# A change to a kernel

A Trainium2 kernel in raw Bass. Each change is traced through the code before it is run; then its result is given, and at the end why.

## The inputs

From the reference program:

~~~python
kernel_name = 'mk_lm_tower_d2_tok_ids512_r4_9b88ed'
~~~

The reference program's inputs, by name, type and shape:

~~~text
x: int32 [4, 512]
L0_tok_token_emb: float32 [128, 128]
L0_tok_time_lin_w: float32 [64]
L0_tok_time_lin_b: float32 [64]
L0_tok_time_w: float32 [64]
L0_tok_time_b: float32 [64]
L0_tok_vel_w1: float32 [64]
L0_tok_vel_b1: float32 [64]
L0_tok_vel_w2: float32 [128, 64]
L0_tok_vel_b2: float32 [128]
L0_tok_vel_ln_g: float32 [128]
L0_tok_vel_ln_b: float32 [128]
L0_tok_dur_lin_w: float32 [64]
L0_tok_dur_lin_b: float32 [64]
L0_tok_dur_w: float32 [64]
L0_tok_dur_b: float32 [64]
L0_attn_Wq: float32 [1024, 128]
L0_attn_Wk: float32 [1024, 128]
L0_attn_Wv: float32 [1024, 128]
L0_attn_Wu: float32 [128, 1024]
L0_ffn_gfc1_w: float32 [128, 128]
L0_ffn_gfc1_b: float32 [128]
L0_ffn_gfc2_w: float32 [8, 128]
L0_ffn_gfc2_b: float32 [8]
L0_ffn_W1: float32 [512, 128]
L0_ffn_b1: float32 [512]
L0_ffn_W2: float32 [128, 512]
L0_ffn_b2: float32 [128]
L0_ffn_ln_g: float32 [128]
L0_ffn_ln_b: float32 [128]
L0_ffn_tv_W1: float32 [8, 512, 128]
L0_ffn_tv_b1: float32 [8, 512]
L0_ffn_tv_W2: float32 [8, 128, 512]
L0_ffn_tv_b2: float32 [8, 128]
L0_ffn_tv_ln_g: float32 [8, 128]
L0_ffn_tv_ln_b: float32 [8, 128]
L1_attn_w_q: float32 [128, 512]
L1_attn_w_k: float32 [128, 512]
L1_attn_w_v: float32 [128, 512]
L1_attn_w_out: float32 [512, 128]
L1_attn_b_out: float32 [128]
L1_ffn_w1: float32 [64, 128, 256]
L1_ffn_b1: float32 [64, 256]
L1_ffn_w2: float32 [64, 256, 128]
L1_ffn_b2: float32 [64, 128]
L1_ffn_router_w: float32 [128, 64]
L1_ffn_router_b: float32 [64]
~~~

## The kernel

This version passes the check below. Parts that the changes do not touch are left out, as marked.

~~~python
import math
import concourse.bass as bass
from concourse import mybir
from contextlib import ExitStack
F32 = mybir.dt.float32
F32R = mybir.dt.float32r
BF16 = mybir.dt.bfloat16
I32 = mybir.dt.int32
ALU = mybir.AluOpType
ACT = mybir.ActivationFunctionType
AX = mybir.AxisListType
B, S, D = 4, 512, 128
T = B * S
NC = T // 512
H = 8
DH1 = 64
F0 = 512
E0 = 8
E, HF, TOPK = 64, 256, 42
DROP = E - TOPK
PADS = -DROP % 8
VC = 6
LN_EPS = 1e-5
LAG = 3
PW = 256
P0 = 4 * F0 // 2 + 5
C_ID, C_ONES, C_MASK = 0, 128, 256
C_IDX, C_POS, C_POW, C_INC, C_VN, C_TN = 384, 390, 392, 424, 456, 496
C_ALL = 498
R_LW, R_LB, R_W, R_B, R_B2, R_G, R_BETA, R_ALL = 0, 128, 256, 384, 512, 640, 768, 896
K_VW1, K_VB1, K_GB1, K_LNG, K_LNB, K_TVG, K_TVB, K_BOUT, K_ALL = 0, 1, 2, 3, 4, 5, 13, 21, 22
def vocabulary_tower(nc, tok, consts, rows, cols, emb, vel_w2t, a0, gfc1t, gfc2t, gfc2b, ffn, a1, rw, rb, ew, eb2,
                     comb_dram, out):
    ctx = ExitStack()
    with ctx:
        def sb(name, shape, dt):
            return ctx.enter_context(nc.sbuf_tensor(name, shape, dt))
        def sem(name):
            return ctx.enter_context(nc.semaphore(name))
        HT = sb("residual", [128, T], F32)
        XN = sb("normed", [128, T], F32)
        XHI = sb("normed_hi", [128, T], F32R)
        XLO = sb("normed_lo", [128, T], F32R)
        CS = sb("constants", [128, C_ALL], F32)
        RW_ = sb("row_params", [128, R_ALL], F32)
        CP = sb("col_params", [128, K_ALL], F32)
        V2T = sb("vel_w2t", [64, 128], F32)
        IDB = sb("ident_bf16", [128, 128], BF16)
        MKB = sb("mask_bf16", [128, 128], BF16)
        FA = sb("arena_f32", [128, 21568], F32)
        RA = sb("arena_f32r", [128, 17408], F32R)
        SM = sb("small", [128, 256], F32)
        def fa(at, n):
            return FA[:, at:at + n]
        def ra(at, n):
            return RA[:, at:at + n]
# ... lines 57 to 59 left out
        SQ = [fa(512 * i, 512) for i in range(NC)]
        TOKI = fa(2048, 2048).bitcast(I32)
        DIST = fa(2048, 2048)
        TOKF = fa(4096, 2048)
        TAB = fa(19501, 768)
        PH = fa(20269, 384)
        KQ = fa(20653, 384)
        VE = fa(21037, 128)
        VH = fa(21165, 40)
        VSQ = fa(21205, 128)
        THI, TLO = ra(0, 768), ra(768, 768)
        OH = [ra(at, 2048) for at in (11264, 13312, 11264, 13312, 9216, 15360)]
        PB = [fa(2048 + 2048 * i, 2048).rearrange("p (i t) -> p i t", i=4) for i in range(2)]
        WL = fa(6144, 4096).rearrange("p (w c) -> p w c", w=4)
        XTM = ra(0, 4096)
        MN = ra(4096, 4096)
        XTB = ra(8192, 1024)
        QHI = [ra(11264 + 1024 * i, 512) for i in range(2)]
        QLO = [ra(11776 + 1024 * i, 512) for i in range(2)]
        PTHI = [ra(13312 + 1024 * i, 512) for i in range(2)]
        PTLO = [ra(13824 + 1024 * i, 512) for i in range(2)]
        OHI = [ra(15360 + 1024 * i, 512) for i in range(2)]
        OLO = [ra(15872 + 1024 * i, 512) for i in range(2)]
        NMAX = SM[:, 0:8]
        DEN = SM[:, 8:16]
        RDEN = SM[:, 16:24]
        TV = fa(10240, 9 * P0).rearrange("p (e c) -> p e c", e=9)
        WM = [fa(2048 + P0 * i, P0) for i in range(2)]
# ... lines 88 to 91 left out
        GMB = fa(20669, 128)
        G1HI, G1LO = ra(0, 128), ra(128, 128)
        WSP = [ra(11264 + 2048 * i, 2048) for i in range(2)]
        H1HI = [ra(at, 512) for at in (15360, 16384, 1024, 2048)]
        H1LO = [ra(at, 512) for at in (15872, 16896, 1536, 2560)]
        UP = [0, 1, 6, 7]
        DG = [fa(7172 + 1024 * i, 1024) for i in range(2)]
        GS = SM[:, 24:28]
        G = SM[:, 32:64].rearrange("p (b e) -> p b e", b=B)
        LNG, LNB = SM[:, 64:65], SM[:, 65:66]
        WRAW = [fa(6144 + 514 * i, 514) for i in range(2)]
        HG = [fa(2048 + 1024 * i, 1024) for i in range(4)]
        CB = [fa(10240 + 2048 * i, 2048) for i in range(2)]
        CT = FA[0:E, 14336:14336 + T]
        LG = fa(16384, 1024).rearrange("p (c e) -> p c e", c=16)
        PR = fa(17408, 1024).rearrange("p (c e) -> p c e", c=16)
        CW = fa(18432, 1024).rearrange("p (c e) -> p c e", c=16)
        KP = fa(19456, 1024).rearrange("p (c e) -> p c e", c=16)
        LW = fa(20480, 16 * (E + PADS)).rearrange("p (c e) -> p c e", c=16)
        RWT = fa(9220, E)
        RBT = fa(9284, E)
        EB2 = FA[0:E, 9348:9348 + 128]
        HHI = [ra(1024 * i, 1024) for i in range(2)]
        HLO = [ra(2048 + 1024 * i, 1024) for i in range(2)]
        WHI = [ra(4096 + 1024 * i, 512) for i in range(2)]
        WLO = [ra(4608 + 1024 * i, 512) for i in range(2)]
        V8 = [SM[:, 184 + 8 * j:192 + 8 * j] for j in range(4)]
        RS16 = SM[:, 80:96]
        MX16 = SM[:, 96:112]
        RP16 = SM[:, 112:128]
        NRP16 = SM[:, 216:232]
        D16 = SM[:, 128:144]
        EPS = SM[:, 144:145]
        ONE = CS[:, C_POW:C_POW + 1]
        TN = CS[:, C_TN:C_TN + 2]
        O1, O2, SEM_, SEMC = SM[:, 148:149], SM[:, 149:150], SM[:, 150:151], SM[:, 151:152]
        VM, VV, VS, VR = SM[:, 152:153], SM[:, 153:154], SM[:, 154:155], SM[:, 155:156]
        RSTD = SM[:, 168:184]
        TVS, T16 = SM[:, 156:158], SM[:, 232:248]
        PS = ctx.enter_context(nc.psum_tensor("banks", [128, 8 * 512], F32))
        def bank(i, n=1):
            return PS[:, 512 * i:512 * (i + n)]
        ld = {k: sem("ld_" + k) for k in ("tok", "const", "rows", "a0", "a1", "ffn", "moe")}
        dve_seq = sem("dve_seq")
        names = """tokens onehot onehot_sq onehot_late onehot_used tab_phase tab_sin vel_gelu vel_e vel_sq vel_std emb_tab emb_mm emb_out
            bf_ready eps_ready
            ln_mean ln_xc ln_sq ln_var ln_std ln_rstd ln_bc ln_out ln_src x_hi x_lo
            xt_mm xt_hi xt_lo mn_mm mn_hi mn_lo
            rden p_pool zero_banks xtb_hi xtb_lo q_mm q_hi q_lo s_mm nmax exp p_done pt_mm pt_hi pt_lo av o_hi o_lo y_mm y_add
            gate_w gate_mm gate_sum gate_bc gate_g gates diag mod_pe mod w_hi w_lo h1_mm h1_act h1_lo y0_mm res0 ln_gain offset
            ffn_out logit_mm router dist inv_sum pair comb comb_t comb_s comb_bc comb_b comb_out
            wsplit h_mm gelu scaled hh hl down final out_done""".split()
        s = {k: sem(k) for k in names}
        wld = [sem(f"ld_expert{i}") for i in range(2)]
        cbd = [sem(f"ld_comb{i}") for i in range(2)]
        block = ctx.enter_context(nc.Block())
        def three(pe, o, w_hi, w_lo, x_hi, x_lo, start, stop, **kw):
            pe.matmul(o, w_hi, x_hi, start=start, stop=False, **kw)
            pe.matmul(o, w_hi, x_lo, start=False, stop=False, **kw)
            return pe.matmul(o, w_lo, x_hi, start=False, stop=stop, **kw)
        def bchunk(t, c):
            return t[:, 512 * c:512 * (c + 1)]
        ORDER = [[3, 2, 1, 0], [0, 1, 2, 3]]
        SBANK = [0, 1, 2, 5]
        def seen(layer, c):
            return 128 * (c + 1) if layer == 0 else 512
        def first_query(layer, j):
            return 128 * j if layer == 0 else 0
        def pair_bank(layer, h):
            return bank((4 if layer == 0 else 0) + h // 2)[:, 256 * (h % 2):256 * (h % 2) + 256]
        @block.sync
        def _(sp):
            sp.dma_start(TOKI, tok.partition_broadcast(128)).then_inc(ld["tok"], 16)
            sp.dma_start(CS[:, :], consts).then_inc(ld["const"], 16)
            sp.dma_start(CP[:, :], cols).then_inc(ld["rows"], 16)
            sp.dma_start(RW_[:, :], rows.partition_broadcast(128)).then_inc(ld["rows"], 16)
            sp.dma_start(TAB[:, 0:128], emb).then_inc(ld["rows"], 16)
            sp.dma_start(V2T[:, :], vel_w2t).then_inc(ld["rows"], 16)
            sp.dma_start(WL, a0).then_inc(ld["a0"], 16)
            sp.dma_start(TV, ffn.rearrange("e p c -> p e c")).then_inc(ld["ffn"], 16)
            sp.wait_ge(s["emb_out"], 4)
            sp.dma_start(GF1, gfc1t).then_inc(ld["ffn"], 16)
            sp.dma_start(GF2, gfc2t).then_inc(ld["ffn"], 16)
            sp.dma_start(GF2B, gfc2b.partition_broadcast(128)).then_inc(ld["ffn"], 16)
            sp.wait_ge(s["mn_lo"], H)
            sp.wait_ge(s["mn_hi"], H)
            sp.dma_start(WL[0:DH1], a1).then_inc(ld["a1"], 16)
            sp.wait_ge(s["mn_lo"], 2 * H)
            sp.wait_ge(s["mn_hi"], 2 * H)
            sp.dma_start(RWT, rw).then_inc(ld["moe"], 16)
            sp.dma_start(RBT, rb.partition_broadcast(128)).then_inc(ld["moe"], 16)
            sp.dma_start(EB2, eb2).then_inc(ld["moe"], 16)
            def weights(e, i):
                sp.dma_start(WRAW[i], ew[bass.ds(e, 1), :, :].rearrange("o p c -> (o p) c")).then_inc(wld[i], 16)
            def shares(e, i):
                sp.dma_start(CB[i], comb_dram[bass.ds(e, 1), :].rearrange("o t -> (o t)").partition_broadcast(128))\
                    .then_inc(cbd[i], 16)
            weights(0, 0)
            weights(1, 1)
            sp.wait_ge(s["comb_s"], 4)
            sp.dma_start(comb_dram, CT).then_inc(s["comb_out"], 16)
            sp.wait_ge(s["comb_out"], 16)
            shares(1, 1)
            def expert(e, i):
                sp.wait_ge(s["gelu"], 4 * (e - 1))
                weights(e, i)
                sp.wait_ge(s["scaled"], 4 * (e - 1))
                shares(e, i)
            with sp.Fori(1, E // 2) as pair:
                expert(2 * pair, 0)
                expert(2 * pair + 1, 1)
            sp.wait_ge(s["final"], NC)
            sp.dma_start(out, HT[:, :]).then_inc(s["out_done"], 16)
            sp.wait_ge(s["out_done"], 16)
        @block.gpsimd
        def _(pool):
            def split_x(n):
                for c in range(NC):
                    pool.wait_ge(s["x_hi"], NC * n + c + 1)
                    nc.gpsimd.tensor_tensor(bchunk(XLO, c), bchunk(XN, c), bchunk(XHI, c).bitcast(F32), ALU.subtract)\
                        .then_inc(s["x_lo"], 1)
            def attention(layer):
                w = [seen(layer, c) for c in ORDER[layer]]
                with pool.Fori(0, B) as b:
                    for h in range(H):
                        for c in range(3):
                            i = h % 2
                            pool.wait_ge(s["rden"], 4 * (H * B * layer + H * b + h) + c + 1)
                            nc.gpsimd.tensor_tensor(PB[i][:, c, 0:w[c]], PB[i][:, c, 0:w[c]],
                                                    RDEN[:, 4 * i + c:4 * i + c + 1].to_broadcast([128, w[c]]),
                                                    ALU.mult).then_inc(s["p_pool"], 1)
            def zero_heads():
                nc.gpsimd.memset(XTB.bitcast(F32), 0.0)
                nc.gpsimd.memset(OHI[0].bitcast(F32), 0.0).then_inc(s["o_hi"], 1)
                nc.gpsimd.memset(PB[1][:, 0:3, :], 0.0).then_inc(s["p_pool"], 3)
                nc.gpsimd.memset(PB[1][:, 3, :], 0.0).then_inc(s["p_done"], 1)
            pool.wait_ge(s["emb_mm"], NC)
            zero_heads()
            split_x(0)
            attention(0)
            split_x(1)
            pool.wait_ge(s["ln_gain"], 2)
            for c in range(NC):
                nc.gpsimd.tensor_tensor(bchunk(HT, c), bchunk(HT, c), LNB.to_broadcast([128, 512]), ALU.add)\
                    .then_inc(s["offset"], 1)
            for m in range(4 * B):
                pool.wait_ge(s["h1_act"], m + 1)
                nc.gpsimd.tensor_tensor(H1LO[m % 4], H1F[m % 4], H1HI[m % 4].bitcast(F32), ALU.subtract)\
                    .then_inc(s["h1_lo"], 1)
            pool.wait_ge(s["res0"], B)
            zero_heads()
            split_x(2)
            for c in range(NC):
                nc.gpsimd.tensor_tensor(bchunk(HT, c), bchunk(HT, c),
                                        CP[:, K_BOUT:K_BOUT + 1].to_broadcast([128, 512]), ALU.add)\
                    .then_inc(s["offset"], 1)
            attention(1)
            split_x(3)
            def split_weights(e, i):
                pool.wait_ge(wld[i], 8 * (e - i) + 16)
                nc.gpsimd.tensor_tensor(WHI[i], WRAW[i][:, 0:512], ONE.to_broadcast([128, 512]), ALU.mult)\
                    .then_inc(s["pair"], 1)
                pool.wait_ge(s["pair"], e + 1)
                nc.gpsimd.tensor_tensor(WLO[i], WRAW[i][:, 0:512], WHI[i].bitcast(F32), ALU.subtract)\
                    .then_inc(s["wsplit"], 1)
            for e in range(2):
                split_weights(e, e)
            with pool.Fori(1, E // 2) as pair:
                for i in range(2):
                    pool.wait_ge(s["down"], 4 * (2 * pair + i) - 4)
                    split_weights(2 * pair + i, i)
        @block.scalar
        def _(act):
            A = nc.scalar.activation
            def head_matrices(layer):
                scale = 1 / math.sqrt(D) if layer == 0 else 1 / math.sqrt(DH1)
                for h in range(0, H, 2):
                    act.wait_ge(s["mn_mm"], H * layer + h + 2)
                    for g in (h, h + 1):
                        m = pair_bank(layer, g)
                        A(MN[:, 512 * g:512 * g + 128], m[:, 0:128], ACT.Copy, scale=scale)
                        A(MN[:, 512 * g + 256:512 * g + 384], m[:, 128:256], ACT.Copy).then_inc(s["mn_hi"], 1)
            act.wait_ge(ld["tok"], 16)
            A(TOKF, TOKI, ACT.Relu).then_inc(s["tokens"], 1)
            act.wait_ge(ld["rows"], 64)
            act.wait_ge(ld["const"], 16)
            A(VH[0:64], CS[0:64, C_VN:C_VN + 40], ACT.Gelu, bias=CP[0:64, K_VB1:K_VB1 + 1],
              scale=CP[0:64, K_VW1:K_VW1 + 1]).then_inc(s["vel_gelu"], 1)
            def onehot(k):
                if k > 4:
                    act.wait_ge(s["onehot_late"], k - 4)
                A(DIST, TOKF, ACT.Square, bias=CS[:, C_IDX + k:C_IDX + k + 1], scale=-1.0).then_inc(s["onehot_sq"], 1)
                act.wait_ge(s["onehot_sq"], k - 3)
                A(OH[k], DIST, ACT.Relu, bias=ONE, scale=-1.0).then_inc(s["onehot_late"], 1)
            act.wait_ge(s["tokens"], 1)
            onehot(4)
# ... lines 288 to 296 left out
            for c in range(NC):
                act.wait_ge(s["emb_mm"], c + 1)
                A(bchunk(HT, c), bank(c), ACT.Copy).then_inc(s["emb_out"], 1)
            def norm(n, split=None):
                def square(c):
                    act.wait_ge(s["ln_xc"], NC * n + c + 1)
                    A(SQ[c], bchunk(XN, c), ACT.Square).then_inc(s["ln_sq"], 1)
                def root(c):
                    act.wait_ge(s["ln_var"], NC * n + c + 1)
                    A(RSTD[:, 4 * c:4 * c + 4], bank(4 + c)[:, 0:4], ACT.Sqrt, bias=EPS)\
                        .then_inc(s["ln_std"], 1)
# ... lines 308 to 311 left out
                root(NC - 1)
                if split is not None:
                    for c in range(NC):
                        act.wait_ge(s["ln_out"], NC * n + c + 1)
                        A(bchunk(XHI, c), bchunk(XN, c), ACT.Copy).then_inc(s["x_hi"], 1)
            def tokens_out(layer):
                for c in range(NC):
                    act.wait_ge(s["xt_mm"], NC * layer + c + 1)
                    A(XTM[:, 1024 * c:1024 * c + 512], bank(4 + c), ACT.Copy).then_inc(s["xt_hi"], 1)
            def attention(layer):
                w = [seen(layer, c) for c in ORDER[layer]]
                lo = [first_query(layer, j) for j in ORDER[layer]]
                def query(n, i):
                    act.wait_ge(s["q_mm"], n)
                    A(QHI[i], bank(0), ACT.Copy).then_inc(s["q_hi"], 1)
                query((H * B + 1) * layer + 1, 0)
                tokens_out(layer)
                def step(b, h, first, second):
                    i, v = h % 2, H * b + h
                    one, two = H * B * layer + v, (H * B + 1) * layer + v
                    def part(j):
                        act.wait_ge(s["pt_mm"], 4 * two + j + 1)
                        if j >= 2:
                            act.wait_ge(s["av"], 4 * two + j - 1)
                        A(PTHI[j % 2][:, lo[j]:512], bank(3 + j % 2)[:, lo[j]:512], ACT.Copy).then_inc(s["pt_hi"], 1)
                    def exps(c):
                        act.wait_ge(s["nmax"], 4 * one + c + 1)
                        A(PB[i][:, c, 0:w[c]], bank(SBANK[c])[:, 0:w[c]], ACT.Exp, bias=NMAX[:, 4 * i + c:4 * i + c + 1],
                          accum_out=DEN[:, 4 * i + c:4 * i + c + 1]).then_inc(s["exp"], 1)
                    if second:
                        part(0)
                        part(1)
                    if first:
                        exps(0)
                        exps(1)
                    if second:
                        part(2)
                    if first:
                        exps(2)
                    if second:
                        part(3)
                    if first:
                        query(two + 2, 1 - i)
                    if first:
                        exps(3)
                    if second:
                        act.wait_ge(s["av"], 4 * two + 4)
                        A(OHI[1 - i], bank(6), ACT.Copy).then_inc(s["o_hi"], 1)
                    if first and h == 0:
                        A(XTB[:, 0:512], XTM.bitcast(F32)[:, bass.ds(1024 * b, 512)], ACT.Copy).then_inc(s["xtb_hi"], 1)
                A(SM[:, 146:147], EPS, ACT.Exp)
                with act.Fori(0, B) as b:
                    for h in range(H):
                        step(b, h, True, True)
                step(B, 0, False, True)
                step(B, 1, False, False)
# ... lines 368 to 377 left out
            def diagonals(b):
                act.wait_ge(s["gates"], b + 1)
                for e in range(E0):
                    ins = A(DG[b % 2][:, 128 * e:128 * (e + 1)], ident, ACT.Identity, scale=G[:, b, e:e + 1])
                ins.then_inc(s["diag"], 1)
# ... lines 383 to 417 left out
            def hi_part(m, k):
                act.wait_ge(s["scaled"], m + 1)
                if not isinstance(m, int) or m >= 2:
                    act.wait_ge(s["down"], m - 1)
                A(HHI[k % 2], HG[k % 4], ACT.Copy).then_inc(s["hh"], 1)
            for k in range(4):
                act.wait_ge(s["h_mm"], k + 1)
                A(HG[k % 4], bank(4 + 2 * (k % 2), 2), ACT.Gelu, bias=WRAW[0][:, 512 + k // 2:513 + k // 2])\
                    .then_inc(s["gelu"], 1)
            for c in range(NC):
                act.wait_ge(s["comb_t"], c + 1)
# ... lines 429 to 434 left out
            def expert(e, i):
                for k in range(4):
                    m = 4 * e + k
                    act.wait_ge(s["h_mm"], m + 1)
                    act.wait_ge(s["hl"], m - 3)
                    g = A(HG[k % 4], bank(4 + 2 * (k % 2), 2), ACT.Gelu, bias=WRAW[i][:, 512 + k // 2:513 + k // 2])
                    g.then_inc(s["gelu"], 1)
                    hi_part(m - 1, k + 3)
            expert(1, 1)
            with act.Fori(1, E // 2) as pair:
                expert(2 * pair, 0)
                expert(2 * pair + 1, 1)
            hi_part(4 * E - 1, 3)
        @block.vector
        def _(dve):
            V = nc.vector
            seq = [0]
            def link(ins):
                seq[0] += 1
                ins.then_inc(dve_seq, 1)
                dve.wait_ge(dve_seq, seq[0])
            def head_matrices(layer):
                scale = 1 / math.sqrt(D) if layer == 0 else 1 / math.sqrt(DH1)
                for h in range(0, H, 2):
                    dve.wait_ge(s["mn_hi"], H * layer + h + 2)
                    for g in (h, h + 1):
                        m = pair_bank(layer, g)
                        V.scalar_tensor_tensor(MN[:, 512 * g + 128:512 * g + 256], m[:, 0:128], scale,
                                               MN[:, 512 * g:512 * g + 128].bitcast(F32), ALU.mult, ALU.subtract)
                        V.tensor_tensor(MN[:, 512 * g + 384:512 * g + 512], m[:, 128:256],
                                        MN[:, 512 * g + 256:512 * g + 384].bitcast(F32), ALU.subtract)\
                            .then_inc(s["mn_lo"], 1)
            V.memset(EPS, LN_EPS).then_inc(s["eps_ready"], 1)
# ... lines 468 to 470 left out
            def onehot(k):
                if k >= 2:
                    dve.wait_ge(s["onehot_used"], k - 1)
                V.tensor_scalar(OH[k], TOKF, CS[:, C_IDX + k:C_IDX + k + 1], None, ALU.is_equal)\
                    .then_inc(s["onehot"], 1)
# ... lines 476 to 481 left out
            for kind in range(2):
                for j in range(2):
                    o = 64 * kind
                    V.scalar_tensor_tensor(tab[:, 1 + 2 * kind + j, 0:64], RW_[:, R_LW + o:R_LW + o + 64], TN[:, j:j + 1],
                                           RW_[:, R_LB + o:R_LB + o + 64], ALU.mult, ALU.add)
                    V.scalar_tensor_tensor(PH[:, 128 * kind + 64 * j:128 * kind + 64 * j + 64],
                                           RW_[:, R_W + o:R_W + o + 64], TN[:, j:j + 1],
                                           RW_[:, R_B + o:R_B + o + 64], ALU.mult, ALU.add)
            p0 = pos[:, 0:1]
            link(V.tensor_scalar(O1, p0, 12.0, None, ALU.is_ge))
            link(V.scalar_tensor_tensor(O2, p0, 24.0, O1, ALU.is_ge, ALU.add))
            link(V.scalar_tensor_tensor(SEM_, O2, -12.0, p0, ALU.mult, ALU.add))
            link(V.tensor_scalar(SEMC, SEM_, math.pi / 6.0, None, ALU.mult))
            pn = PH[:, 256:384].rearrange("p (i a b) -> p i a b", a=2, b=2)
            kn = KQ[:, 256:384].rearrange("p (i a b) -> p i a b", a=2, b=2)
            for b_ in range(2):
                V.tensor_scalar(pn[:, :, 0, b_], CS[:, C_POW:C_POW + 32], O2, None, ALU.mult)
                last = V.tensor_scalar(pn[:, :, 1, b_], CS[:, C_INC:C_INC + 32], SEMC, None, ALU.mult)
            link(last)
            link(V.tensor_scalar(KQ, PH, 1 / (2 * math.pi), None, ALU.mult))
# ... lines 502 to 511 left out
            link(V.reduce_sum(VM[0:40], ve, AX.X))
            link(V.tensor_scalar(VM[0:40], VM[0:40], 1.0 / D, None, ALU.mult))
            link(V.tensor_scalar(ve, ve, VM[0:40], None, ALU.subtract))
            link(V.tensor_tensor(VSQ[0:40], ve, ve, ALU.mult))
            link(V.reduce_sum(VR[0:40], VSQ[0:40], AX.X))
            V.tensor_scalar(VV[0:40], VR[0:40], 1.0 / D, None, ALU.mult).then_inc(s["vel_sq"], 1)
            dve.wait_ge(s["vel_std"], 1)
            link(V.reciprocal(VS[0:40], VS[0:40]))
            link(V.tensor_scalar(ve, ve, VS[0:40], None, ALU.mult))
            link(V.tensor_tensor(ve, ve, RW_[0:40, R_G:R_G + 128], ALU.mult))
            dve.wait_ge(s["tab_sin"], 2)
            link(V.tensor_tensor(tab[32:40, 5, :], ve[32:40], RW_[32:40, R_BETA:R_BETA + 128], ALU.add))
            link(V.tensor_copy(THI, TAB))
            V.tensor_tensor(TLO, TAB, THI.bitcast(F32), ALU.subtract).then_inc(s["emb_tab"], 1)
            onehot(2)
            onehot(3)
            head_matrices(0)
            def norm(n, src, gain=None):
                def center(c):
                    dve.wait_ge(s["ln_mean"], NC * n + c + 1)
                    V.tensor_tensor(bchunk(XN, c), bchunk(src, c), bank(c), ALU.subtract).then_inc(s["ln_xc"], 1)
                def invert(c):
                    dve.wait_ge(s["ln_std"], NC * n + c + 1)
                    V.reciprocal(RSTD[:, 4 * c:4 * c + 4], RSTD[:, 4 * c:4 * c + 4]).then_inc(s["ln_rstd"], 1)
                def scale(c):
                    dve.wait_ge(s["ln_bc"], NC * n + c + 1)
                    if gain is None:
                        ins = V.tensor_tensor(bchunk(XN, c), bchunk(XN, c), bank(c), ALU.mult)
                    else:
                        ins = V.scalar_tensor_tensor(bchunk(XN, c), bchunk(XN, c), gain, bank(c), ALU.mult, ALU.mult)
                    ins.then_inc(s["ln_out"], 1)
                for c in range(NC):
# ... lines 544 to 549 left out
            def tokens_out(layer):
                for c in range(NC):
                    dve.wait_ge(s["xt_hi"], NC * layer + c + 1)
                    V.tensor_tensor(XTM[:, 1024 * c + 512:1024 * (c + 1)], bank(4 + c),
                                    XTM[:, 1024 * c:1024 * c + 512].bitcast(F32), ALU.subtract).then_inc(s["xt_lo"], 1)
            def attention(layer):
                w = [seen(layer, c) for c in ORDER[layer]]
                lo = [first_query(layer, j) for j in ORDER[layer]]
                def query(n, i):
                    dve.wait_ge(s["q_hi"], n)
                    V.tensor_tensor(QLO[i], bank(0), QHI[i].bitcast(F32), ALU.subtract).then_inc(s["q_lo"], 1)
                query((H * B + 1) * layer + 1, 0)
                tokens_out(layer)
                dve.wait_ge(s["zero_banks"], layer + 1)
                def step(b, h, first, second):
                    i, v = h % 2, H * b + h
                    one, two = H * B * layer + v, (H * B + 1) * layer + v
                    def part(j):
                        dve.wait_ge(s["pt_hi"], 4 * two + j + 1)
                        V.tensor_tensor(PTLO[j % 2][:, lo[j]:512], bank(3 + j % 2)[:, lo[j]:512],
                                        PTHI[j % 2][:, lo[j]:512].bitcast(F32), ALU.subtract).then_inc(s["pt_lo"], 1)
                    def top(c):
                        dve.wait_ge(s["s_mm"], 4 * one + c + 1)
                        V.tensor_reduce(NMAX[:, 4 * i + c:4 * i + c + 1], bank(SBANK[c])[:, 0:w[c]], AX.X, ALU.max,
                                        negate=True).then_inc(s["nmax"], 1)
                    def over(c):
                        col = slice(4 * i + c, 4 * i + c + 1)
                        dve.wait_ge(s["exp"], 4 * one + c + 1)
                        V.reciprocal(RDEN[:, col], DEN[:, col]).then_inc(s["rden"], 1)
                    dve.wait_ge(s["o_hi"], (H * B + 2) * layer + v + 1)
                    V.tensor_tensor(OLO[i], bank(6), OHI[i].bitcast(F32), ALU.subtract).then_inc(s["o_lo"], 1)
                    if first:
                        top(0)
# ... lines 583 to 586 left out
                    if h == 1:
                        at = bass.ds(512 * ((b + B - 1) % B), 512) if not isinstance(b, int) else slice(1536, 2048)
                        dve.wait_ge(s["y_mm"], (B + 1) * layer + b + 1)
                        if layer == 1:
                            dve.wait_ge(s["offset"], 2 * NC)
                        V.tensor_tensor(HT[:, at], bank(7), HT[:, at], ALU.add).then_inc(s["y_add"], 1)
                    if first:
                        over(0)
# ... lines 595 to 602 left out
                    if first:
# ... lines 604 to 607 left out
                        V.tensor_scalar(PB[i][:, 3, 0:w[3]], PB[i][:, 3, 0:w[3]], RDEN[:, 4 * i + 3:4 * i + 4], None,
                                        ALU.mult).then_inc(s["p_done"], 1)
                    if first and h == 0:
                        dve.wait_ge(s["av"], 4 * two + 4)
# ... lines 612 to 617 left out
                step(B, 1, False, False)
            norm(0, HT)
            attention(0)
            norm(1, HT)
            head_matrices(1)
            for k, (col, base, o) in enumerate(((K_TVG, K_LNG, LNG), (K_TVB, K_LNB, LNB))):
                T8 = T16[:, 8 * k:8 * k + 8]
                link(V.tensor_scalar(T8, CP[:, col:col + E0], CP[:, base:base + 1], None, ALU.subtract))
                link(V.reduce_sum(TVS[:, k:k + 1], T8, AX.X))
                V.scalar_tensor_tensor(o, TVS[:, k:k + 1], 0.03, CP[:, base:base + 1], ALU.mult, ALU.add)\
                    .then_inc(s["ln_gain"], 1)
            dve.wait_ge(s["gate_w"], 1)
            V.tensor_tensor(G1LO, GF1, G1HI.bitcast(F32), ALU.subtract).then_inc(s["gate_w"], 1)
            def gates(b):
                dve.wait_ge(s["gate_sum"], b + 1)
                if b:
                    dve.wait_ge(s["gate_g"], b)
                V.tensor_scalar(GMB, GS[:, b:b + 1].to_broadcast([128, 128]), 1.0 / S, None, ALU.mult)\
                    .then_inc(s["gate_bc"], 1)
                dve.wait_ge(s["gate_g"], b + 1)
                V.tensor_tensor(G[:, b, :], bank(0)[:, 8 * b:8 * b + 8], GF2B, ALU.add).then_inc(s["gates"], 1)
            def modulate(b):
                if b >= 2:
                    dve.wait_ge(s["res0"], b - 1)
                    dve.wait_ge(s["h1_act"], 4 * (b - 1))
                dve.wait_ge(s["gates"], b + 1)
                w = WM[b % 2][:, PW:P0]
                for e in range(E0):
                    ins = V.scalar_tensor_tensor(w, TV[:, 1 + e, PW:P0], G[:, b, e:e + 1],
                                                 TV[:, 0, PW:P0] if e == 0 else w, ALU.mult, ALU.add)
                    if e < E0 - 1:
                        link(ins)
                ins.then_inc(s["mod"], 1)
            def finish(b):
                dve.wait_ge(s["y0_mm"], 4 * (b + 1))
                V.scalar_tensor_tensor(bchunk(XN, b), bank(2 + b % 2), WM[b % 2][:, 1028:1029], bchunk(XN, b),
                                       ALU.add, ALU.add).then_inc(s["res0"], 1)
            gates(0)
            for b in range(B):
# ... lines 657 to 661 left out
                V.tensor_tensor(WSP[b % 2][:, 1024:1024 + PW], bank(4 + b % 2)[:, 0:PW], WSP[b % 2][:, 0:PW].bitcast(F32),
                                ALU.subtract)
                V.tensor_tensor(WSP[b % 2][:, 1024 + PW:2048], WM[b % 2][:, PW:1024],
                                WSP[b % 2][:, PW:1024].bitcast(F32), ALU.subtract).then_inc(s["w_lo"], 1)
                if b >= 1:
                    finish(b - 1)
            finish(B - 1)
            norm(2, XN, LNG)
            for c in range(NC):
                dve.wait_ge(s["ln_out"], NC * 2 + c + 1)
                dve.wait_ge(s["offset"], c + 1)
                ins = V.tensor_tensor(bchunk(HT, c), bchunk(HT, c), bchunk(XN, c), ALU.add)
                ins.then_inc(s["ffn_out"], 1)
            norm(3, HT)
            attention(1)
            norm(4, HT)
            dve.wait_ge(s["logit_mm"], 1)
            dve.wait_ge(ld["moe"], 48)
            def over(x):
                return x.unsqueeze(2).to_broadcast([128, 16, E])
            V.memset(LW[:, :, E:E + PADS], 1e30)
            link(V.tensor_tensor(LG, bank(4, 2).rearrange("p (c e) -> p c e", c=16),
                                 RBT.unsqueeze(1).to_broadcast([128, 16, E]), ALU.add))
            link(V.tensor_reduce(MX16, LG, AX.X, ALU.max))
            link(V.tensor_tensor(LG, LG, over(MX16), ALU.subtract))
            V.tensor_scalar(LG, LG, -87.33654, None, ALU.max).then_inc(s["router"], 1)
            dve.wait_ge(s["router"], 1)
            link(V.tensor_scalar(LW[:, :, 0:E], LG, -1.0, None, ALU.mult))
            free = [0]
            def drop(q):
# ... lines 692 to 703 left out
            def share(q):
                cw, col = CW[:, 4 * q:4 * q + 4, :], slice(4 * q, 4 * q + 4)
                dve.wait_ge(dve_seq, seq[0])
                dve.wait_ge(s["dist"], q + 2)
                link(V.scalar_tensor_tensor(cw, LW[:, 4 * q:4 * q + 4, 0:E], 0.0, cw, ALU.is_ge, ALU.mult))
                link(V.reduce_sum(D16[:, col], cw, AX.X))
                link(V.reciprocal(D16[:, col], D16[:, col]))
                V.tensor_tensor(cw, cw, D16[:, col].unsqueeze(2).to_broadcast([128, 4, E]), ALU.mult)\
                    .then_inc(s["comb"], 1)
            drop(0)
            drop(1)
            dve.wait_ge(s["dist"], 1)
            link(V.reciprocal(RP16, RS16))
            V.tensor_scalar(NRP16, RP16, -1.0, None, ALU.mult).then_inc(s["inv_sum"], 1)
            drop(2)
            share(0)
# ... lines 720 to 722 left out
            share(3)
            def lo_part(m, k):
                dve.wait_ge(s["hh"], m + 1)
                V.tensor_tensor(HLO[k % 2], HG[k % 4], HHI[k % 2].bitcast(F32), ALU.subtract).then_inc(s["hl"], 1)
            def weigh(m, k, i):
                dve.wait_ge(s["gelu"], m + 1)
                V.tensor_tensor(HG[k % 4], HG[k % 4], CB[i][:, 1024 * (k % 2):1024 * (k % 2) + 1024], ALU.mult)\
                    .then_inc(s["scaled"], 1)
            def expert(e, i, first=False):
                for k in range(4):
                    m = 4 * e + k
                    if first and k == 0:
                        dve.wait_ge(s["comb_b"], NC)
                    elif k == 0:
                        dve.wait_ge(cbd[i], 8 * (e + i))
                    weigh(m, k, i)
                    if not (first and k == 0):
                        lo_part(m - 1, k + 3)
            expert(0, 0, True)
            expert(1, 1)
            with dve.Fori(1, E // 2) as pair:
                expert(2 * pair, 0)
                expert(2 * pair + 1, 1)
            lo_part(4 * E - 1, 3)
            dve.wait_ge(s["down"], 4 * E)
            for c in range(NC):
                V.tensor_tensor(bchunk(HT, c), bchunk(HT, c), bank(c), ALU.add).then_inc(s["final"], 1)
        @block.tensor
        def _(pe):
            def head_matrices(layer):
                k = 128 if layer == 0 else DH1
                pe.wait_ge(ld["a0" if layer == 0 else "a1"], 16)
                if layer == 1:
                    pe.wait_ge(s["ln_out"], 2 * NC)
                for h in range(H):
                    hs = slice(128 * h, 128 * (h + 1))
                    m = pair_bank(layer, h)
                    pe.matmul(m[:, 0:128], WL[0:k, 0, hs], WL[0:k, 1, hs], start=True, stop=True)
                    pe.matmul(m[:, 128:256], WL[0:k, 2, hs], WL[0:k, 3, hs], start=True, stop=True)\
                        .then_inc(s["mn_mm"], 1)
            pe.wait_ge(ld["rows"], 64)
            pe.wait_ge(s["vel_gelu"], 1)
            pe.matmul(bank(0)[0:40, 0:128], VH[0:64], V2T[:, :], start=True, stop=True).then_inc(s["vel_e"], 1)
            head_matrices(0)
            pe.wait_ge(s["emb_tab"], 1)
            for k in range(VC):
                if k < 4:
                    pe.wait_ge(s["onehot"], k + 1)
                else:
                    pe.wait_ge(s["onehot_late"], k - 3)
                for c in range(NC):
# ... lines 774 to 781 left out
            def norm(n, src, ready):
                def var(c):
                    pe.wait_ge(s["ln_sq"], NC * n + c + 1)
                    for j in range(4):
                        ins = pe.matmul(bank(4 + c)[:, j:j + 1], SQ[c][:, 128 * j:128 * (j + 1)], mean_w[:, 0:1],
                                        start=True, stop=True)
                    ins.then_inc(s["ln_var"], 1)
                def spread(c):
                    pe.wait_ge(s["ln_rstd"], NC * n + c + 1)
                    for j in range(4):
                        ins = pe.transpose(bank(c)[:, 128 * j:128 * (j + 1)],
                                           RSTD[:, 4 * c + j:4 * c + j + 1].to_broadcast([128, 128]), ident)
                    ins.then_inc(s["ln_bc"], 1)
                if n == 0:
# ... lines 796 to 804 left out
            def tokens_out(layer):
                n = 0 if layer == 0 else 3
                for c in range(NC):
                    pe.wait_ge(s["ln_out"], NC * n + c + 1)
                    for j in range(4):
                        ins = pe.transpose(bank(4 + c)[:, 128 * j:128 * (j + 1)],
                                           XN[:, 512 * c + 128 * j:512 * c + 128 * (j + 1)], ident)
                    ins.then_inc(s["xt_mm"], 1)
            def attention(layer):
                x_lo = NC * (0 if layer == 0 else 2)
                pe.wait_ge(s["x_lo"], x_lo + 1)
                pe.wait_ge(s["mn_lo"], H * (layer + 1))
                def query(b, h):
                    m = MN[:, 512 * h:512 * h + 256]
                    at = bass.ds(512 * b, 512)
                    three(pe, bank(0), m[:, 0:128], m[:, 128:256], XHI[:, at], XLO[:, at], True, True)\
                        .then_inc(s["q_mm"], 1)
# ... lines 822 to 826 left out
                def step(b, h, first, second):
                    i, v = h % 2, H * b + h
                    one, two = H * B * layer + v, (H * B + 1) * layer + v
                    def turn(k):
# ... lines 831 to 833 left out
                        elif k == 0:
                            pe.wait_ge(s["p_pool"], 3 * (one + layer + 1))
                        if k == (3 if layer == 0 else 0):
                            pe.wait_ge(s["p_done"], one + layer + 1)
                        if k >= 2:
                            pe.wait_ge(s["pt_lo"], 4 * two + k - 1)
                        for c in range(j if layer == 0 else 0, 4):
                            ins = pe.transpose(bank(3 + k % 2)[:, 128 * c:128 * (c + 1)],
                                               PB[1 - i][:, ORDER[layer].index(c), 128 * j:128 * (j + 1)], ident)
                        ins.then_inc(s["pt_mm"], 1)
                    def scores(k, hi=True, lo=True):
# ... lines 845 to 850 left out
                        elif h == 0:
                            pe.wait_ge(s["p_done"], one + layer + 1)
                        else:
                            pe.wait_ge(s["exp"], 4 * (one - 1) + k + 1)
                        if k == 1 and hi:
                            pe.wait_ge(s["q_hi"], two + 1)
                        qs = slice(128 * c, 128 * (c + 1))
                        o = bank(SBANK[k])[:, 0:w]
                        xh = XHI[:, bass.ds(512 * b, w)]
# ... lines 860 to 881 left out
                    def project():
                        g = (h - 2) % H
                        pe.wait_ge(s["o_lo"], (H * B + 2) * layer + v + 1)
                        if g == 0:
                            pe.wait_ge(s["y_add"], (B + 1) * layer + b + 1)
                        n = MN[:, 512 * g + 256:512 * g + 512]
                        ins = three(pe, bank(7), n[:, 0:128], n[:, 128:256], OHI[i], OLO[i], g == 0, g == H - 1,
                                    skip_group_check=True)
                        if g == H - 1:
                            ins.then_inc(s["y_mm"], 1)
# ... lines 892 to 906 left out
                    if first:
# ... lines 908 to 910 left out
                        pe.wait_ge(s["exp"], 4 * one + 1)
                        query((b + 1) % B if h == H - 1 else b, (h + 1) % H)
                    if second:
                        mix(2)
# ... lines 915 to 919 left out
                step(B, 1, False, False)
            norm(0, HT, lambda c: pe.wait_ge(s["emb_out"], NC))
            tokens_out(0)
            attention(0)
            norm(1, HT, lambda c: pe.wait_ge(s["y_add"], B + 1))
            head_matrices(1)
            pe.wait_ge(s["gate_w"], 2)
# ... lines 927 to 929 left out
            def gates(b):
                pe.wait_ge(s["gate_bc"], b + 1)
                pe.matmul(bank(0)[:, 8 * b:8 * b + 8], GMB, GF2, start=True, stop=True).then_inc(s["gate_g"], 1)
            gates(0)
            def up(m):
                b, j = m // 4, m % 4
                if j == 0:
                    pe.wait_ge(s["w_lo"], b + 1)
                if m >= 4:
                    pe.wait_ge(s["h1_act"], m - 3)
                w = WSP[b % 2]
                three(pe, bank(UP[j]), w[:, 128 * j:128 * (j + 1)], w[:, 1024 + 128 * j:1024 + 128 * (j + 1)],
                      bchunk(XHI, b), bchunk(XLO, b), True, True).then_inc(s["h1_mm"], 1)
            def down0(m):
                b, j = m // 4, m % 4
                if j == 0 and b >= 2:
                    pe.wait_ge(s["res0"], b - 1)
                pe.wait_ge(s["h1_lo"], m + 1)
                w = WSP[b % 2]
                three(pe, bank(2 + b % 2), w[:, 512 + 128 * j:512 + 128 * (j + 1)],
                      w[:, 1536 + 128 * j:1536 + 128 * (j + 1)], H1HI[j], H1LO[j], j == 0, j == 3)\
                    .then_inc(s["y0_mm"], 1)
            def modulate(b):
                o = bank(4 + b % 2)[:, 0:PW]
                if b < 2:
                    pe.wait_ge(s["gate_sum"], NC)
                else:
                    pe.wait_ge(s["w_lo"], b - 1)
                pe.matmul(o, ident, TV[:, 0, 0:PW], start=True, stop=False)
                pe.wait_ge(s["diag"], b + 1)
                for e in range(E0):
                    ins = pe.matmul(o, DG[b % 2][:, 128 * e:128 * (e + 1)], TV[:, 1 + e, 0:PW], start=False,
                                    stop=e == E0 - 1)
                ins.then_inc(s["mod_pe"], 1)
# ... lines 964 to 973 left out
            norm(2, XN, lambda c: pe.wait_ge(s["res0"], B))
            norm(3, HT, lambda c: pe.wait_ge(s["ffn_out"], c + 1))
            tokens_out(1)
            attention(1)
            norm(4, HT, lambda c: pe.wait_ge(s["y_add"], 2 * (B + 1)))
            pe.wait_ge(ld["moe"], 48)
            for c in range(16):
                if c % 4 == 0:
                    pe.wait_ge(s["ln_out"], 4 * NC + c // 4 + 1)
                ins = pe.matmul(PS[:, 2048 + E * c:2048 + E * (c + 1)], XN[:, 128 * c:128 * (c + 1)], RWT, start=True,
                                stop=True)
            ins.then_inc(s["logit_mm"], 1)
            def rise(m, k, i):
                if not isinstance(m, int) or m >= 2:
                    pe.wait_ge(s["gelu"], m - 1)
                f = slice(128 * (k // 2), 128 * (k // 2 + 1))
                for j in range(2):
                    c = 2 * (k % 2) + j
                    ins = three(pe, bank(4 + 2 * (k % 2) + j), WHI[i][:, f], WLO[i][:, f], bchunk(XHI, c), bchunk(XLO, c),
                                True, True)
                ins.then_inc(s["h_mm"], 1)
            def fall(m, k, i, last=False):
                pe.wait_ge(s["hl"], m + 1)
                f = slice(256 + 128 * (k // 2), 256 + 128 * (k // 2 + 1))
                for j in range(2):
                    c = 2 * (k % 2) + j
                    h = slice(512 * j, 512 * (j + 1))
                    ins = three(pe, bank(c), WHI[i][:, f], WLO[i][:, f], HHI[k % 2][:, h], HLO[k % 2][:, h], False, last,
                                skip_group_check=True)
                ins.then_inc(s["down"], 1)
            def expert(e, i):
                pe.wait_ge(s["wsplit"], e + 1)
                for k in range(4):
                    rise(4 * e + k, k, i)
                    fall(4 * e + k - LAG, (k - LAG) % 4, i if k >= LAG else 1 - i)
            pe.wait_ge(s["x_lo"], 4 * NC)
            pe.wait_ge(s["wsplit"], 1)
            pe.wait_ge(s["router"], 1)
            for k in range(4):
                rise(k, k, 0)
            for c in range(NC):
                pe.wait_ge(s["comb"], c + 1)
                for j in range(4):
                    ins = pe.transpose(bank(c)[0:E, 128 * j:128 * (j + 1)], CW[:, 4 * c + j, :], ident)
                ins.then_inc(s["comb_t"], 1)
                pe.wait_ge(s["gelu"], 3 if c < 2 else 4)
                for j in range(4):
                    ins = pe.transpose(bank(4 + c)[:, 128 * j:128 * (j + 1)],
                                       CW[:, 4 * c + j, 0:1].to_broadcast([128, 128]), ident)
                ins.then_inc(s["comb_bc"], 1)
            for c in range(NC):
                pe.wait_ge(s["comb_s"], c + 1)
                pe.matmul(bank(c), EB2, CT[:, 512 * c:512 * (c + 1)], start=True, stop=False, skip_group_check=True)
            fall(0, 0, 0)
            pe.wait_ge(s["comb_b"], NC)
            expert(1, 1)
            with pe.Fori(1, E // 2) as pair:
                expert(2 * pair, 0)
                expert(2 * pair + 1, 1)
            for m in range(4 * E - LAG, 4 * E):
                fall(m, m % 4, 1, last=m >= 4 * E - 2)
def kernel(**inputs):
    import numpy as np
    import concourse.bacc as bacc
    from concourse.bass_utils import run_bass_kernel_spmd
    x = {k: np.asarray(v) for k, v in inputs.items()}
    f = np.float32
    consts = np.zeros((128, C_ALL), f)
    p = np.arange(128)
    consts[:, C_ID:C_ID + 128] = np.eye(128)
    consts[:, C_ONES:C_ONES + 128] = 1.0 / D
    consts[:, C_MASK:C_MASK + 128] = np.where(p[None, :] <= p[:, None], 0.0, -1e30)
    for k, (first, n) in enumerate(((0, 128), (128, 125), (253, 125), (418, 125), (543, 125), (378, 40))):
        consts[:, C_IDX + k] = np.where(p < n, first + p, -1)
    consts[:, C_POS] = p
    consts[:, C_TN] = p / 250
    consts[:, C_TN + 1] = (125 + p) / 250
    consts[:, C_POW:C_POW + 32] = 0.5 ** np.arange(32)
# ... lines 1052 to 1066 left out
    def by_head(w, n):
        return w.reshape(H, n, -1).transpose(1, 0, 2).reshape(n, -1)
# ... lines 1069 to 1072 left out
    def modulated(w1, w2, b1, b2):
        return np.concatenate([w1.T, w2.T.reshape(4, 128, D).transpose(1, 0, 2).reshape(128, -1),
                               b1.reshape(4, 128).T, b2[:, None]], 1)
# ... lines 1076 to 1089 left out
    args = [nc.dram_tensor("in_" + k, v.shape, mybir.dt.from_np(v.dtype), kind="ExternalInput").ap()
            for k, v in given.items()]
    comb = nc.dram_tensor("comb", (E, T), F32, kind="Internal").ap()
    out = nc.dram_tensor("out", (D, T), F32, kind="ExternalOutput").ap()
# ... lines 1094 to 1097 left out
~~~

## The check

Each version is built for the chip and then run in the instruction-level simulator with its race detector on. The run must end, and the outputs must be finite and agree with the reference within bounds. A version can fail by a data race, a semaphore race, a deadlock, NaN or inf, wrong values, a read of memory that it has not written, or a refusal by the build. The simulator fills memory that was never written with NaN and refuses most reads of bytes that still belong to an earlier tile. The race detector takes semaphore waits and drains, with what follows from them, as order. Queue order serves between TensorE's matmuls and transposes, except in the row-tile case below; on another engine it does not order a compute instruction's write after an earlier compute instruction's read, whatever the distance. It also counts as data races, when nothing orders them, two engines on one PSUM bank and 32-partition quadrant, reads included; two matmuls from different row tiles of one tiling mode into one bank and quadrant; and two Pool instructions in which different Q7 cores both read or both write the same 16 partitions, the cores being counted from each operand's start partition. A wait on an engine's compute instruction covers its earlier compute instructions. Most reads of SBUF or PSUM bytes last written under another tensor's name are refused, padding included.

## Change 1, to the kernel above

~~~diff
--- before.py
+++ after.py
@@ -140,7 +140,7 @@
             rden p_pool zero_banks xtb_hi xtb_lo q_mm q_hi q_lo s_mm nmax exp p_done pt_mm pt_hi pt_lo av o_hi o_lo y_mm y_add
             gate_w gate_mm gate_sum gate_bc gate_g gates diag mod_pe mod w_hi w_lo h1_mm h1_act h1_lo y0_mm res0 ln_gain offset
             ffn_out logit_mm router dist inv_sum pair comb comb_t comb_s comb_bc comb_b comb_out
-            wsplit h_mm gelu scaled hh hl down final out_done""".split()
+            wsplit1 wsplit2 h_mm gelu scaled hh hl down final out_done""".split()
         s = {k: sem(k) for k in names}
         wld = [sem(f"ld_expert{i}") for i in range(2)]
         cbd = [sem(f"ld_comb{i}") for i in range(2)]
@@ -193,16 +193,18 @@
             sp.wait_ge(s["comb_out"], 16)
             shares(1, 1)
             def expert(e, i):
-                sp.wait_ge(s["gelu"], 4 * (e - 1))
+                sp.wait_ge(s["down"], 4 * e - 5)
                 weights(e, i)
                 sp.wait_ge(s["scaled"], 4 * (e - 1))
                 shares(e, i)
             with sp.Fori(1, E // 2) as pair:
                 expert(2 * pair, 0)
                 expert(2 * pair + 1, 1)
-            sp.wait_ge(s["final"], NC)
-            sp.dma_start(out, HT[:, :]).then_inc(s["out_done"], 16)
-            sp.wait_ge(s["out_done"], 16)
+            for half in range(2):
+                sp.wait_ge(s["final"], 2 * half + 2)
+                sp.dma_start(out[:, T // 2 * half:T // 2 * (half + 1)], HT[:, T // 2 * half:T // 2 * (half + 1)])\
+                    .then_inc(s["out_done"], 16)
+            sp.wait_ge(s["out_done"], 32)
         @block.gpsimd
         def _(pool):
             def split_x(n):
@@ -247,19 +249,25 @@
                     .then_inc(s["offset"], 1)
             attention(1)
             split_x(3)
-            def split_weights(e, i):
-                pool.wait_ge(wld[i], 8 * (e - i) + 16)
-                nc.gpsimd.tensor_tensor(WHI[i], WRAW[i][:, 0:512], ONE.to_broadcast([128, 512]), ALU.mult)\
+            def split_weights(e, i, w):
+                c = slice(256 * w, 256 * w + 256)
+                nc.gpsimd.tensor_tensor(WHI[i][:, c], WRAW[i][:, c], ONE.to_broadcast([128, 256]), ALU.mult)\
                     .then_inc(s["pair"], 1)
-                pool.wait_ge(s["pair"], e + 1)
-                nc.gpsimd.tensor_tensor(WLO[i], WRAW[i][:, 0:512], WHI[i].bitcast(F32), ALU.subtract)\
-                    .then_inc(s["wsplit"], 1)
+                pool.wait_ge(s["pair"], 2 * e + w + 1)
+                nc.gpsimd.tensor_tensor(WLO[i][:, c], WRAW[i][:, c], WHI[i][:, c].bitcast(F32), ALU.subtract)\
+                    .then_inc(s["wsplit2" if w else "wsplit1"], 1)
             for e in range(2):
-                split_weights(e, e)
+                pool.wait_ge(wld[e], 16)
+                split_weights(e, e, 0)
+                split_weights(e, e, 1)
             with pool.Fori(1, E // 2) as pair:
                 for i in range(2):
-                    pool.wait_ge(s["down"], 4 * (2 * pair + i) - 4)
-                    split_weights(2 * pair + i, i)
+                    e = 2 * pair + i
+                    pool.wait_ge(wld[i], 8 * (e - i) + 16)
+                    pool.wait_ge(s["h_mm"], 4 * e - 4)
+                    split_weights(e, i, 0)
+                    pool.wait_ge(s["down"], 4 * e - 4)
+                    split_weights(e, i, 1)
         @block.scalar
         def _(act):
             A = nc.scalar.activation
@@ -744,8 +752,8 @@
                 expert(2 * pair, 0)
                 expert(2 * pair + 1, 1)
             lo_part(4 * E - 1, 3)
-            dve.wait_ge(s["down"], 4 * E)
             for c in range(NC):
+                dve.wait_ge(s["down"], 4 * E - 1 + c // 2)
                 V.tensor_tensor(bchunk(HT, c), bchunk(HT, c), bank(c), ALU.add).then_inc(s["final"], 1)
         @block.tensor
         def _(pe):
@@ -1002,12 +1010,14 @@
                                 skip_group_check=True)
                 ins.then_inc(s["down"], 1)
             def expert(e, i):
-                pe.wait_ge(s["wsplit"], e + 1)
+                pe.wait_ge(s["wsplit1"], e + 1)
                 for k in range(4):
+                    if k == LAG:
+                        pe.wait_ge(s["wsplit2"], e + 1)
                     rise(4 * e + k, k, i)
                     fall(4 * e + k - LAG, (k - LAG) % 4, i if k >= LAG else 1 - i)
             pe.wait_ge(s["x_lo"], 4 * NC)
-            pe.wait_ge(s["wsplit"], 1)
+            pe.wait_ge(s["wsplit1"], 1)
             pe.wait_ge(s["router"], 1)
             for k in range(4):
                 rise(k, k, 0)
@@ -1024,6 +1034,7 @@
             for c in range(NC):
                 pe.wait_ge(s["comb_s"], c + 1)
                 pe.matmul(bank(c), EB2, CT[:, 512 * c:512 * (c + 1)], start=True, stop=False, skip_group_check=True)
+            pe.wait_ge(s["wsplit2"], 1)
             fall(0, 0, 0)
             pe.wait_ge(s["comb_b"], NC)
             expert(1, 1)
~~~

### Trace

1. The hunks in order.
 - Names: `wsplit` becomes `wsplit1` and `wsplit2`.
 - SP `expert`: the wait before `weights(e, i)` moves from `gelu >= 4(e-1)` to `down >= 4e-5`. The buffer is `WRAW[i]`.
 - SP tail: the output goes as two DMAs, after `final` 2 and 4, and `out_done` is awaited at 32.
 - Pool: `split_weights` works on 256-column halves of `WHI[i]`/`WLO[i]`. `pair` is awaited at 2e+w+1. The loop waits `wld[i]`, then `h_mm >= 4e-4` for half 0, and `down >= 4e-4` for half 1.
 - DVE tail: `down >= 4E-1+c//2` is awaited per chunk, banks 0-3.
 - PE: `wsplit1` is awaited at expert start, `wsplit2` before k == LAG and before `fall(0, 0, 0)`.

2. Do the halves match what PE reads? `rise` uses `f = slice(128 * (k // 2), ...)`, so columns 0:128 and 128:256. `fall` uses 256 + 128*(k//2), so 256:512. Half 0 is therefore only for rises and half 1 only for falls. The bias sits in `WRAW[i][:, 512:514]`, which neither half touches. All operands are SBUF with 256 columns on 128 partitions, and `ONE.to_broadcast([128, 256])` matches. Each Q7 core stays on its own partitions, since every operand starts at partition 0.

3. The `pair` count. Each expert now gives two increments. e=0: waits 1, 2; e=1: 3, 4; e=2 (pair=1, i=0): 5, 6; e=63: 127, 128. Each wait equals the total after the WHI write just issued, so the WLO read of WHI is ordered. The printed code has no other user of `pair`.

4. Does SP overwrite `WRAW[i]` too early? The readers for expert e-2 are Pool's splits and four Gelus, m = 4e-8 .. 4e-5, which read the bias. The new wait `down >= 4e-5` means `fall(4e-6)` has finished, and its own chain needs only the Gelu of 4e-6. Is Gelu 4e-5 still running? On PE, `fall(4e-6)` is issued in expert e-1 at k=1, after `rise(4e-3)`. That rise has `pe.wait_ge(s["gelu"], m - 1)`, which is 4e-4, so Gelus 0..4e-5 are complete.
 - e=2: down 3, `fall(2)`, after `rise(5)` which waited gelu 4; Gelus 0..3 are expert 0's.
 - e=3: down 7, `fall(6)`, after `rise(9)` which waited gelu 8.
 - e=63: down 247, `fall(246)`, after `rise(249)` which waited gelu 248.
 The bias reads are covered exactly, with no slack.

5. Pool's reads of `WRAW[i]` for e-2: half 0 is covered by `wsplit1 >= e-1` at the start of expert e-2, half 1 by `wsplit2 >= e-1` before its k=3 (for expert 0, before `fall(0)`). Both PE waits precede `fall(4e-6)`. Ordered.

6. May Pool write half 0 after `h_mm >= 4e-4`? That count means rises 0..4e-5 are done, the last being expert e-2's fourth. e=2: 4; e=3: 8; e=63: 248. Falls of e-2 may still be running, but they read columns 256:512. Pool's own earlier read of WHI half 0 (its WLO subtract) needs order too, since queue order is not enough for a write after a read: those rises followed `wsplit1`, which fires on that subtract. Half 1: `down >= 4e-4` means falls through 4e-5 are done, and they followed `wsplit2`. Both halves are closed.

7. Does PE read weights before they are written? The prologue waits `wsplit1 >= 1` and runs rises 0..3 on half 0. `wsplit2 >= 1` precedes `fall(0)`. Expert 1: `wsplit1 >= 2`, rise 4, fall 1 on buffer 0 (half 1 ready), rise 5, fall 2, rise 6, fall 3; then `wsplit2 >= 2`, rise 7, fall 4 on buffer 1. In expert e the falls 4e-3..4e-1 use `1 - i`, whose `wsplit2 >= e` was awaited one expert before. The tail falls 253..255 use buffer 1, for which `wsplit2 >= 64` was awaited in expert 63. No gap.

8. Is there a cycle? Expert 2's weights need `fall(2)`, issued in expert 1 at k=1. Pool's half 0 then needs the DMA and rise 3; half 1 needs `fall(3)`, at expert 1 k=2. PE first waits for expert 2 after expert 1's k=3. Expert 1's own `wsplit1` and `wsplit2` waits need only the prologue splits, which use `wld` 16. Next, Pool on e=3 waits for its DMA, which needs down 7, at expert 2 k=1; expert 2's half 1 was finished earlier on Pool from down 4, so expert 2's k=3 is not held. SP's other wait, `scaled >= 4(e-1)`, follows Gelus already done and `cbd` loads already issued: for e=2, expert 0 takes its shares from ACT; for e=3, expert 1's come from `shares(1, 1)`. At the last trip, e=63 needs down 247 and 248, both in expert 62. No cycle.

9. Semaphore races on `wld[i]`. The Pool wait at 8(e-i)+16 is 32 for e=2 and e=3. The next DMA on the same semaphore is issued only after a fall that follows `wsplit1` for the earlier expert, hence after Pool's earlier wait. Two increments of one `wld` are never in flight together. `h_mm`, `down`, `wsplit1` and `wsplit2` each rise from one engine in order.

10. Does ACT see expert e's bias landed? Gelu m waits `h_mm >= m + 1`; `rise(4e)` waits `wsplit1 >= e+1`; Pool had waited the full DMA count. The Trainium skill (DMA: Bandwidth & Descriptors) says only the full 16 means all data landed, and each of these waits takes the full count.

11. The DVE tail. `down` 255 is `fall(254)`, k=2, banks 0 and 1, their last write, with `last` true. DVE then reads banks 0 and 1 while `fall(255)` writes banks 2 and 3. The Trainium skill (PSUM — Partial Sum Buffer) makes the collision unit the bank and quadrant, and the banks differ. Chunks 2 and 3 wait 256, after the last matmul. No wrong partial sum results.

12. The output. `final >= 2` covers HT columns 0:1024, chunks 0 and 1; `final >= 4` the rest. `T // 2 * half` evaluates to 0 and 1024, so slices are 0:1024 and 1024:2048. DVE writes chunks 2 and 3 outside the first DMA's range. Both DMAs add to `out_done`, and the only wait is at the total, 32, so no intermediate value is trusted.

13. Left-out lines (ACT 429-434, parts of norm, attention and others) could name `wsplit`; they are not visible, and every printed use has been renamed. One extra semaphore keeps the total, roughly 120, under the 256 on the core, of which some are reserved.

14. Weighing: no place was left open. The riskiest new access is the weights DMA into `WRAW[i]` over the bias of expert e-2 after `down >= 4e-5`; `pe.wait_ge(s["gelu"], m - 1)` in `rise(4e-3)`, issued before `fall(4e-6)`, closes it. The forecast is that the version passes.

Verdict before the run: it passes the check (chance of passing: 93 in 100).

### Result

The version passed the check.

## Why change 1 passed

A near version failed with a data race:

~~~text
RaceCondition: Single-core race (core 0)
WRITE(arena_f32) without proper synchronization with prior op READ(arena_f32) which is Pool instruction #249, but this WRITE is only synchronized with Pool instructions through #247. The current op is SDMA packets on HWDGE queue of SP (qSPDynamicHW) engines 0,1,2,3,4,5,6,7,8,9,10,11,12,13,14,15 (#19 on engine 0).
Prior Instruction I-487 :  PL TensorTensor wait:S[pair]>=2 out=[dt.float32r@arena_f32r_set+4864:[[17408, 128], [1, 256]]] in=[dt.float32@arena_f32_set+6400:[[21568, 128], [1, 256]], dt.float32@arena_f32r_set+4352:[[17408, 128], [1, 256]]] op=AluOpType.subtract  update:S[wsplit2]++1
[cut]
~~~

From that version to this one:

~~~diff
--- before.py
+++ after.py
@@ -194,5 +194,5 @@
             shares(1, 1)
             def expert(e, i):
-                sp.wait_ge(s["gelu"], 4 * (e - 1))
+                sp.wait_ge(s["down"], 4 * e - 5)
                 weights(e, i)
                 sp.wait_ge(s["scaled"], 4 * (e - 1))
~~~

The delicate place is SP reloading `WRAW[i]` while Pool may still be splitting the old expert's second half. In the passing kernel one `wsplit` covered all 512 columns, so `gelu >= 4(e-1)` implied both Pool reads were done.

After the split, rises wait only for `wsplit1` until `k == LAG`, and the prologue rises 0..3 wait for `wsplit1` alone. For e=2, four Gelus therefore prove nothing about half 1 of expert 0.

The near version kept that wait and raced. The message names the subtract with `S[pair]>=2`, reading `arena_f32` at +6400, which is 6144 + 256 (`WRAW[0][:, 256:512]`), and updating `wsplit2`. The writer was ordered through #247, likely the half-0 subtract, but not #249.

`sp.wait_ge(s["down"], 4 * e - 5)` gives down 3 for e=2. That is `fall(2)`, issued after `fall(0, 0, 0)` and its `pe.wait_ge(s["wsplit2"], 1)`. For e=63 it is 247, `fall(246)`, in expert 62 after expert 61's `wsplit2` wait.

Bias reads stay covered by `pe.wait_ge(s["gelu"], m - 1)`. The deciding rule, that the write needs a semaphore path from the Pool read, comes from the check and the message.

On a chip. No chip run of this version is shown, and a pass in the simulator leaves that open.

The trace in hindsight. The forecast was right. Step 5 decided it: both splits of expert e-2 precede `fall(4e-6)`.

Step 4 is false in "needs only the Gelu of 4e-6": `hi_part(m - 1, k + 3)` is issued on ACT after Gelu m, so `hh` for 4e-6 also follows Gelu 4e-5. The bias is covered twice.

Step 13 is false in "roughly 120": the printed names give 93, plus 7 `ld`, `dve_seq`, 2 `wld` and 2 `cbd`, so 105.

Step 14 ranks the bias as riskiest, but the near run raced on the half-1 Pool read.

The result settles step 13's doubt about a leftover `wsplit` in the left-out lines. Step 8 rested partly on left-out ACT lines for expert 0's shares.

To carry over. When one completion semaphore is split in two for halves of a buffer, recheck each wait that reached the old one indirectly, such as the reload DMA here, and confirm that its chain now covers each half that the wait relies on.
